# A change to a kernel

A Trainium2 kernel in raw Bass. Each change is traced through the code before it is run; then its result is given, and at the end why.

## The inputs

From the reference program:

~~~python
kernel_name = 'mk_gnn_ffn_d1_gnn_r32_29fac0'
~~~

The reference program's inputs, by name, type and shape:

~~~text
x: float32 [3125, 256]
src: int32 [50000]
dst: int32 [50000]
edge_weight: float32 [50000]
L0_gnn_W: float32 [256, 256]
L0_gnn_b: float32 [256]
L0_ffn_sW1: float32 [256, 256]
L0_ffn_sb1: float32 [256]
L0_ffn_sW2: float32 [256, 128]
L0_ffn_sb2: float32 [128]
L0_ffn_sW3: float32 [128, 256]
L0_ffn_sb3: float32 [256]
L0_ffn_eW1: float32 [4, 256, 128]
L0_ffn_eb1: float32 [4, 128]
L0_ffn_eW2: float32 [4, 128, 64]
L0_ffn_eb2: float32 [4, 64]
L0_ffn_eW3: float32 [4, 64, 256]
L0_ffn_eb3: float32 [4, 256]
L0_ffn_gW: float32 [256, 4]
L0_ffn_gb: float32 [4]
~~~

## The kernel

This version passes the check below.

~~~python
from contextlib import ExitStack
import concourse.bass as bass
from concourse import mybir
P = 128
F32 = mybir.dt.float32
BF16 = mybir.dt.bfloat16
I32 = mybir.dt.int32
ALU = mybir.AluOpType
ACT = mybir.ActivationFunctionType
AX_X = mybir.AxisListType.X
LN_EPS = 1e-5
N_NODES, N_EDGES, D = 3125, 50000, 256
KD = D // P
N_TILES = -(-N_NODES // P)
TAIL = N_NODES - (N_TILES - 1) * P
PAIR = 2 * P
N_PAIRS = N_NODES // PAIR
N_CHUNKS = -(-N_EDGES // P)
TAIL_EDGES = N_EDGES - (N_CHUNKS - 1) * P
STEP = 8
BATCH = 8
PER_PAIR = PAIR // STEP
BATCHES = PER_PAIR // BATCH
COLS = -(-N_CHUNKS // BATCH) * BATCH
MARGIN = 44
WINDOW = STEP + 2 * MARGIN
LAST_CHUNKS = N_CHUNKS - N_PAIRS * PER_PAIR
LOW = -(-MARGIN // STEP)
CARRY = STEP * (max(LOW, LAST_CHUNKS) - 1) + STEP + MARGIN
SUMS = PAIR + CARRY
E = 4
H1 = 6
GEN = 4
assert N_EDGES == N_NODES * P // STEP and COLS % GEN == 0 and SUMS <= 512
assert LOW < LAST_CHUNKS <= BATCH and CARRY >= TAIL
def build(nc, x, ends, ends_tail, wgt, wgt_tail, gnn_wt, gnn_b, sw1, ew1, b1,
          sw2, ew2, b2, sw3, ew3, b3, gate_w, gate_b, out, force_general=False):
    table = nc.dram_tensor("normalised_rows", [N_NODES, D], F32)
    with ExitStack() as ctx:
        def sb(name, shape, dt=F32):
            return ctx.enter_context(nc.sbuf_tensor(name, shape, dt))
        def bank(name):
            return ctx.enter_context(nc.psum_tensor(name, [P, 512], F32))
        def sem(name):
            return ctx.enter_context(nc.semaphore(name))
        x_sb = sb("x_sb", [P, N_TILES, D])
        xn_all = sb("xn_all", [P, N_TILES, D])
        stats0 = sb("stats0", [P, N_TILES, 6])
        mv0 = sb("mv0", [P, N_TILES, 2])
        std0 = sb("std0", [P, N_TILES])
        rstd0 = sb("rstd0", [P, N_TILES])
        row_stats = sb("row_stats", [P, PER_PAIR, 6])
        row_mv = sb("row_mv", [P, PER_PAIR, 2])
        row_std = sb("row_std", [P, PER_PAIR])
        row_rstd = sb("row_rstd", [P, PER_PAIR])
        row_shift = sb("row_shift", [P, PER_PAIR])
        shift0 = sb("shift0", [P, N_TILES])
        eps = sb("eps", [P, 1])
        ends_all = sb("ends_all", [P, COLS, 2], I32)
        src_all, dst_i = ends_all[:, :, 0], ends_all[:, :, 1]
        dst_f = sb("dst_f", [P, COLS])
        rel_all = sb("rel_all", [P, COLS])
        w_all = sb("w_all", [P, COLS])
        starts = sb("starts", [P, COLS])
        away = sb("away", [P, COLS])
        away_max = sb("away_max", [P, 1])
        farthest = sb("farthest", [1, 1])
        flag = sb("flag", [1, 1], I32)
        src_now = sb("src_now", [P, 2, PER_PAIR], I32)
        rel_now = sb("rel_now", [P, 2, PER_PAIR])
        w_now = sb("w_now", [P, 2, PER_PAIR])
        rows = sb("rows", [P, PER_PAIR, D])
        select = sb("select", [P, PER_PAIR, WINDOW])
        ident = sb("ident", [P, P])
        iota = sb("iota", [P, P])
        before = sb("before", [P, E, E])
        owner = sb("owner", [E + 1, 2, P])
        zero_l = sb("zero_l", [1, P], BF16)
        zero_r = sb("zero_r", [1, 512], BF16)
        gnn_wt_sb = sb("gnn_wt_sb", [P, KD, D])
        gnn_b_sb = sb("gnn_b_sb", [P, D])
        sw1_sb = sb("sw1_sb", [P, KD, D])
        ew1_sb = sb("ew1_sb", [P, KD, E, P])
        b1_sb = sb("b1_sb", [P, H1])
        sw2_sb = sb("sw2_sb", [P, KD, P])
        ew2_sb = sb("ew2_sb", [P, E, P])
        b2_sb = sb("b2_sb", [P, 3])
        sw3_sb = sb("sw3_sb", [P, D])
        ew3_sb = sb("ew3_sb", [P, 2, D])
        b3_sb = sb("b3_sb", [E + 1, D])
        gate_w_sb = sb("gate_w_sb", [P, KD, E])
        gate_b_sb = sb("gate_b_sb", [P, E])
        sums = [sb(f"sums{k}", [P, KD, SUMS]) for k in range(2)]
        x1 = sb("x1", [P, 2, D])
        stats = sb("stats", [P, 2, 6])
        mv = sb("mv", [P, 2, 2])
        std = sb("std", [P, 2])
        rstd = sb("rstd", [P, 2])
        xn = sb("xn", [P, 2, D])
        xt = sb("xt", [P, KD, PAIR])
        logit = sb("logit", [P, 2, E])
        top = sb("top", [P, 2])
        low = sb("low", [P, 2, E])
        ex = sb("ex", [P, 2, E])
        total = sb("total", [P, 2])
        inv = sb("inv", [P, 2])
        gate = sb("gate", [P, 2, E])
        gtop = sb("gtop", [P, 2])
        glow = sb("glow", [P, 2, E])
        gex = sb("gex", [P, 2, E])
        ahead = sb("ahead", [P, 2, E, E])
        tied = sb("tied", [P, 2, E, E])
        rank = sb("rank", [P, 2, E])
        kept = sb("kept", [P, 2, E])
        ktotal = sb("ktotal", [P, 2])
        kinv = sb("kinv", [P, 2])
        mix = sb("mix", [P, 2, E + 1])
        mix_t = sb("mix_t", [E + 1, PAIR])
        h1 = sb("h1", [P, H1, PAIR])
        h2 = sb("h2", [P, 3, PAIR])
        y = sb("y", [P, 2, D])
        agg_all = sb("agg_all", [P, KD, N_TILES * P])
        agg_ps = [ctx.enter_context(nc.psum_tensor(f"agg{k}_ps", [P, KD, 512], F32)) for k in range(2)]
        tok_ps = bank("tok_ps")
        mid_ps = bank("mid_ps")
        hid_ps = [bank(f"hid{k}_ps") for k in range(2)]
        experts2_ps, shared2_ps = hid_ps
        gen_select = select[:, :, :].rearrange("p j n -> p (j n)")[:, 0:GEN * P].rearrange(
            "p (j n) -> p j n", j=GEN)
        def by_half(t):
            return t[:, :].rearrange("p (k n) -> p k n", k=2)
        LG = 0
        MT = P
        s_x = [sem(f"s_x{g}") for g in range(7)]
        s_ends = sem("s_ends")
        s_edges = sem("s_edges")
        s_w = sem("s_w")
        s_pad = sem("s_pad")
        s_const = sem("s_const")
        s_stats0 = sem("s_stats0")
        s_var0 = sem("s_var0")
        s_std0 = sem("s_std0")
        s_rstd0 = sem("s_rstd0")
        s_shift0 = sem("s_shift0")
        s_normed = sem("s_normed")
        s_normed_v = sem("s_normed_v")
        s_row_stats = sem("s_row_stats")
        s_row_var = sem("s_row_var")
        s_row_std = sem("s_row_std")
        s_row_rstd = sem("s_row_rstd")
        s_row_shift = sem("s_row_shift")
        s_row_normed = sem("s_row_normed")
        s_edge = sem("s_edge")
        s_resid = sem("s_resid")
        s_table = sem("s_table")
        s_away = sem("s_away")
        s_away_t = sem("s_away_t")
        s_flag = sem("s_flag")
        s_src = sem("s_src")
        s_staged = sem("s_staged")
        s_rows = [sem(f"s_rows{j}") for j in range(PER_PAIR)]
        s_select = [sem(f"s_select{b}") for b in range(BATCHES)]
        s_used = [sem(f"s_used{b}") for b in range(BATCHES)]
        s_summed = sem("s_summed")
        s_copied = sem("s_copied")
        s_combined = sem("s_combined")
        steps_of_pair = (
            "lin x1 stats var std rstd xn turned xt logits h1a h1b h1 l2 h2 mix mix_turned spread mixt mixed end y "
            "logit top low ex total inv gate gtop ahead tied tied_before glow gex order rank kept "
            "ktotal kinv").split()
        s = {n: sem("ffn_" + n) for n in steps_of_pair}
        s_l1 = [sem(f"s_l1_{k}") for k in range(3)]
        s_held = {n: sem(f"s_held_{n}") for n in ("pool", "pe", "dve")}
        s_out = sem("s_out")
        s_gen_rows = [sem(f"s_gen_rows{j}") for j in range(GEN)]
        s_gen_idx = sem("s_gen_idx")
        s_gen_rel = sem("s_gen_rel")
        s_gen_sel = sem("s_gen_sel")
        s_gen_sum = sem("s_gen_sum")
        s_gen_add = sem("s_gen_add")
        groups = [(4 * g, 4) for g in range(6)] + [(N_TILES - 1, 1)]
        N_LOADS = 16
        block = ctx.enter_context(nc.Block())
        def tile_shape(tiles):
            return (2, P, PAIR) if tiles == 2 else (1, TAIL, TAIL)
        @block.sync
        def _(sp):
            sp.dma_start(ends_all[:, 0:N_CHUNKS - 1, :], ends).then_inc(s_ends, 16)
            sp.dma_start(w_all[:, 0:N_CHUNKS - 1], wgt).then_inc(s_edges, 16)
            for g, (t0, n) in enumerate(groups):
                if n == 4:
                    sp.dma_start(x_sb[:, t0:t0 + n, :],
                                 x[t0 * P:(t0 + n) * P, :].rearrange("(t p) d -> p t d", p=P)
                                 ).then_inc(s_x[g], 16)
                else:
                    sp.dma_start(x_sb[0:TAIL, t0, :], x[t0 * P:N_NODES, :]).then_inc(s_x[g], 16)
            for g, (t0, n) in enumerate(groups):
                sp.wait_ge(s_normed, g + 1)
                sp.wait_ge(s_normed_v, min(g + 1, 6))
                if n == 4:
                    sp.dma_start(table[t0 * P:(t0 + n) * P, :].rearrange("(t p) d -> p t d", p=P),
                                 xn_all[:, t0:t0 + n, :]).then_inc(s_table, 16)
                else:
                    sp.dma_start(table[t0 * P:N_NODES, :], xn_all[0:TAIL, t0, :]).then_inc(s_table, 16)
            def load(dst_ap, src_ap):
                sp.dma_start(dst_ap, src_ap).then_inc(s_w, 16)
            sp.wait_ge(s_pad, 6)
            load(gnn_b_sb[:, :], gnn_b.to_broadcast([P, D]))
            load(gnn_wt_sb[:, :, :], gnn_wt.rearrange("(k p) n -> p k n", p=P))
            load(gate_w_sb[:, :, :], gate_w.rearrange("(k p) n -> p k n", p=P))
            load(gate_b_sb[:, :], gate_b.to_broadcast([P, E]))
            load(sw1_sb[:, :, :], sw1.rearrange("(k p) n -> p k n", p=P))
            load(ew1_sb[:, :, :, :], ew1)
            for e in range(E):
                half = 64 * (e % 2)
                load(ew2_sb[:, e, half:half + 64], ew2[e])
            load(b1_sb[:, :], b1)
            load(sw2_sb[:, :, :], sw2.rearrange("(k p) n -> p k n", p=P))
            load(b2_sb[:, :], b2)
            load(sw3_sb[:, :], sw3)
            load(ew3_sb[:, :, :], ew3)
            load(b3_sb[:, :], b3)
            def store(q, tiles):
                sp.wait_ge(s["y"], q + 1)
                if tiles == 2:
                    sp.dma_start(out[bass.ds(q * PAIR, PAIR), :].rearrange("(t p) d -> p t d", p=P),
                                 y[:, :, :]).then_inc(s_out, 16)
                else:
                    sp.dma_start(out[N_PAIRS * PAIR:N_NODES, :], y[0:TAIL, 0, :]).then_inc(s_out, 16)
            with sp.Fori(0, N_PAIRS) as q:
                store(q, 2)
            store(N_PAIRS, 1)
            sp.wait_ge(s_out, 16 * (N_PAIRS + 1))
        @block.gpsimd
        def _(pool):
            pool.iota(starts[:, :], pattern=[[STEP, COLS]], base=-MARGIN, channel_multiplier=0,
                      allow_small_or_imprecise_dtypes=True).then_inc(s_const, 1)
            pool.iota(iota[:, :], pattern=[[1, P]], base=0, channel_multiplier=0,
                      allow_small_or_imprecise_dtypes=True).then_inc(s_const, 1)
            pool.memset(ident[:, :], 0.0).then_inc(s_const, 1)
            pool.memset(before[:, :, :], 1.0).then_inc(s_const, 1)
            pool.memset(owner[:, :, :], 1.0).then_inc(s_const, 1)
            pool.wait_ge(s_const, 5)
            pool.affine_select(out=ident[:, :], in_=ident[:, :], compare_op=ALU.not_equal, fill=1.0,
                               base=0, pattern=[[-1, P]], channel_multiplier=1).then_inc(s_const, 1)
            pool.affine_select(out=before[:, :, :], in_=before[:, :, :], compare_op=ALU.is_gt,
                               fill=0.0, base=0, pattern=[[1, E], [-1, E]],
                               channel_multiplier=0).then_inc(s_const, 1)
            pool.affine_select(out=owner[:, :, :], in_=owner[:, :, :], compare_op=ALU.is_ge,
                               fill=0.0, base=0, pattern=[[P, 2], [1, P]],
                               channel_multiplier=-64).then_inc(s_const, 1)
            pool.wait_ge(s_const, 8)
            pool.affine_select(out=owner[:, :, :], in_=owner[:, :, :], compare_op=ALU.is_ge,
                               fill=0.0, base=63, pattern=[[-P, 2], [-1, P]],
                               channel_multiplier=64).then_inc(s_const, 1)
            pool.wait_ge(s_src, 1)
            for j in range(PER_PAIR):
                pool.indirect_dma_start(
                    rows[:, j, :], None, x[:, :],
                    bass.IndirectOffsetOnAxis(ap=src_now[:, 0, j:j + 1], axis=0)
                ).then_inc(s_rows[j], 16)
            pool.wait_ge(s_table, 16 * len(groups))
            pool.wait_ge(s_flag, 1)
            def gather_pair(i, parity, chunks=PER_PAIR):
                pool.wait_ge(s_staged, i + 1)
                pool.sem_inc(s_held["pool"], 1)
                for j in range(chunks):
                    if j % BATCH == 0:
                        pool.wait_ge(s_used[j // BATCH], i)
                        pool.sem_inc(s_held["pool"], 1)
                    pool.indirect_dma_start(
                        rows[:, j, :], None, table[:, :],
                        bass.IndirectOffsetOnAxis(ap=src_now[:, parity, j:j + 1], axis=0)
                    ).then_inc(s_rows[j], 16)
            with pool.If(pool.value_load(flag[0:1, 0:1], min_val=0, max_val=1)):
                pool.wait_ge(s_row_normed, 1)
                with pool.Fori(0, COLS // GEN) as g:
                    pool.wait_ge(s_gen_idx, g + 1)
                    pool.sem_inc(s_held["pool"], 1)
                    for j in range(GEN):
                        pool.indirect_dma_start(
                            rows[:, j, :], None, table[:, :],
                            bass.IndirectOffsetOnAxis(ap=src_now[:, 1, j:j + 1], axis=0)
                        ).then_inc(s_gen_rows[j], 16)
            with pool.Else():
                gather_pair(1, 1)
                with pool.Fori(2, N_PAIRS, 2) as i:
                    gather_pair(i, 0)
                    gather_pair(i + 1, 1)
                gather_pair(N_PAIRS, 0, LAST_CHUNKS)
        @block.scalar
        def _(act):
            act.wait_ge(s_pad, 2)
            act.dma_start(ends_all[0:TAIL_EDGES, N_CHUNKS - 1:N_CHUNKS, :],
                          ends_tail).then_inc(s_edges, 16)
            act.dma_start(w_all[0:TAIL_EDGES, N_CHUNKS - 1:N_CHUNKS], wgt_tail).then_inc(s_edges, 16)
            act.wait_ge(s_pad, 7)
            for g, (t0, n) in enumerate(groups):
                r = P if n == 4 else TAIL
                act.wait_ge(s_var0, g + 1)
                act.activation(std0[0:r, t0:t0 + n], mv0[0:r, t0:t0 + n, 1], ACT.Sqrt,
                               bias=eps[0:r, :]).then_inc(s_std0, 1)
                act.wait_ge(s_shift0, g + 1)
                for t in range(t0, t0 + min(n, 3)):
                    last = act.activation(xn_all[0:r, t, :], x_sb[0:r, t, :], ACT.Identity,
                                          bias=shift0[0:r, t:t + 1], scale=rstd0[0:r, t:t + 1])
                last.then_inc(s_normed, 1)
            def normalise_rows(b):
                c = slice(b * BATCH, (b + 1) * BATCH)
                act.wait_ge(s_row_var, b + 1)
                act.activation(row_std[:, c], row_mv[:, c, 1], ACT.Sqrt,
                               bias=eps[:, :]).then_inc(s_row_std, 1)
                act.wait_ge(s_row_shift, b + 1)
                for j in range(b * BATCH, (b + 1) * BATCH):
                    last = act.activation(rows[:, j, :], rows[:, j, :], ACT.Identity,
                                          bias=row_shift[:, j:j + 1], scale=row_rstd[:, j:j + 1])
                last.then_inc(s_row_normed, 1)
            def copy_sums(q, parity):
                act.wait_ge(s_summed, q + 1)
                if not (isinstance(q, int) and q == 0):
                    act.wait_ge(s["lin"], q)
                act.activation(sums[parity][:, :, :], agg_ps[parity][:, :, 0:SUMS],
                               ACT.Copy).then_inc(s_copied, 1)
            def ffn(q, tiles):
                T, r, tok = tile_shape(tiles)
                first = isinstance(q, int) and q == 0
                n = q + 1
                act.wait_ge(s["var"], n)
                act.activation(std[0:r, 0:T], mv[0:r, 0:T, 1], ACT.Sqrt,
                               bias=eps[0:r, :]).then_inc(s["std"], 1)
                act.wait_ge(s["turned"], n)
                if not first:
                    act.wait_ge(s_l1[2], q)
                act.activation(xt[:, :, 0:tok], by_half(mid_ps)[:, :, 0:tok],
                               ACT.Copy).then_inc(s["xt"], 1)
                act.wait_ge(s["low"], n)
                act.activation(ex[0:r, 0:T, :], low[0:r, 0:T, :], ACT.Exp).then_inc(s["ex"], 1)
                if not first:
                    act.wait_ge(s["l2"], q)
                def relu1(k):
                    act.wait_ge(s_l1[k], n)
                    for m in (2 * k, 2 * k + 1):
                        last = act.activation(h1[:, m, 0:tok], by_half(hid_ps[k % 2])[:, m % 2, 0:tok],
                                              ACT.Relu, bias=b1_sb[:, m:m + 1])
                    last.then_inc(s[("h1a", "h1b", "h1")[k]], 1)
                relu1(0)
                act.wait_ge(s["glow"], n)
                act.activation(gex[0:r, 0:T, :], glow[0:r, 0:T, :], ACT.Exp).then_inc(s["gex"], 1)
                relu1(1)
                relu1(2)
                act.wait_ge(s["l2"], n)
                if not first:
                    act.wait_ge(s["end"], q)
                act.activation(h2[:, 0, 0:tok], shared2_ps[:, 0:tok], ACT.Relu, bias=b2_sb[:, 0:1])
                for k in range(2):
                    last = act.activation(h2[:, 1 + k, 0:tok], by_half(experts2_ps)[:, k, 0:tok],
                                          ACT.Relu, bias=b2_sb[:, 1 + k:2 + k])
                last.then_inc(s["h2"], 1)
            normalise_rows(0)
            act.wait_ge(s_flag, 1)
            with act.If(act.value_load(flag[0:1, 0:1], min_val=0, max_val=1)):
                ffn(0, 2)
                with act.Fori(1, N_PAIRS) as q:
                    ffn(q, 2)
                ffn(N_PAIRS, 1)
            with act.Else():
                for b in range(1, BATCHES):
                    normalise_rows(b)
                copy_sums(0, 0)
                ffn(0, 2)
                with act.Fori(1, N_PAIRS - 1, 2) as q:
                    copy_sums(q, 1)
                    ffn(q, 2)
                    copy_sums(q + 1, 0)
                    ffn(q + 1, 2)
                copy_sums(N_PAIRS - 1, 1)
                ffn(N_PAIRS - 1, 2)
                ffn(N_PAIRS, 1)
        @block.tensor
        def _(pe):
            pe.wait_ge(s_const, 9)
            pe.wait_ge(s_away, 1)
            pe.transpose(mid_ps[0:1, 0:P], away_max[:, :], ident[:, :]).then_inc(s_away_t, 1)
            pe.wait_ge(s_flag, 1)
            pe.wait_ge(s_pad, 7)
            def clear(parity):
                for k in range(KD):
                    pe.matmul(agg_ps[parity][:, k, 0:SUMS], zero_l[:, :], zero_r[:, 0:SUMS],
                              start=True, stop=False, skip_group_check=True)
            def add_chunk(j, parity, first_node):
                skip = max(-first_node, 0)
                for k in range(KD):
                    last = pe.matmul(agg_ps[parity][:, k, first_node + skip:first_node + WINDOW],
                                     rows[:, j, k * P:(k + 1) * P], select[:, j, skip:],
                                     start=False, stop=False, skip_group_check=True)
                return last
            def ffn(q, tiles, ready, sums_q):
                T, r, tok = tile_shape(tiles)
                first = isinstance(q, int) and q == 0
                n = q + 1
                def linear():
                    if first:
                        pe.wait_ge(s_w, 16 * N_LOADS)
                    pe.wait_ge(ready[0], ready[1])
                    if not first:
                        pe.wait_ge(s["y"], q)
                    for t in range(T):
                        for k in range(KD):
                            last = pe.matmul(tok_ps[0:r, t * D:(t + 1) * D],
                                             sums_q[:, k, t * P:t * P + r],
                                             gnn_wt_sb[:, k, :], start=(k == 0), stop=(k == KD - 1))
                    last.then_inc(s["lin"], 1)
                def turn():
                    pe.wait_ge(s["xn"], n)
                    if not first:
                        pe.wait_ge(s["mixt"], q)
                    for t in range(T):
                        for k in range(KD):
                            last = pe.transpose(mid_ps[:, k * PAIR + t * P:k * PAIR + t * P + r],
                                                xn[0:r, t, k * P:(k + 1) * P], ident[0:r, 0:r])
                    last.then_inc(s["turned"], 1)
                def logits():
                    pe.wait_ge(s["xt"], n)
                    for t in range(T):
                        for k in range(KD):
                            last = pe.matmul(mid_ps[0:r, LG + t * E:LG + (t + 1) * E],
                                             xt[:, k, t * P:t * P + r], gate_w_sb[:, k, :],
                                             start=(k == 0), stop=(k == KD - 1))
                    last.then_inc(s["logits"], 1)
                def layer1(b):
                    if b == 2:
                        pe.wait_ge(s["h1a"], n)
                    elif not first:
                        pe.wait_ge(s["h2"], q)
                    for m in (2 * b, 2 * b + 1):
                        for k in range(KD):
                            w = sw1_sb[:, k, m * P:(m + 1) * P] if m < 2 else ew1_sb[:, k, m - 2, :]
                            last = pe.matmul(by_half(hid_ps[b % 2])[:, m % 2, 0:tok], w, xt[:, k, 0:tok],
                                             start=(k == 0), stop=(k == KD - 1))
                    last.then_inc(s_l1[b], 1)
                def layer2():
                    pe.wait_ge(s["h1"], n)
                    for k in range(KD):
                        pe.matmul(shared2_ps[:, 0:tok], sw2_sb[:, k, :], h1[:, k, 0:tok],
                                  start=(k == 0), stop=(k == KD - 1))
                    for e in range(E):
                        last = pe.matmul(by_half(experts2_ps)[:, e // 2, 0:tok], ew2_sb[:, e, :],
                                         h1[:, 2 + e, 0:tok], start=(e % 2 == 0), stop=(e % 2 == 1))
                    last.then_inc(s["l2"], 1)
                def turn_gates():
                    pe.wait_ge(s["mix"], n)
                    for t in range(T):
                        last = pe.transpose(mid_ps[0:E + 1, MT + t * P:MT + t * P + r],
                                            mix[0:r, t, :], ident[0:r, 0:r])
                    last.then_inc(s["mix_turned"], 1)
                def spread():
                    pe.wait_ge(s["mixt"], n)
                    pe.wait_ge(s["x1"], n)
                    for k in range(2):
                        last = pe.matmul(by_half(tok_ps)[:, k, 0:tok], owner[:, k, :],
                                         mix_t[:, 0:tok], start=True, stop=True)
                    last.then_inc(s["spread"], 1)
                def layer3():
                    pe.wait_ge(s["mixed"], n)
                    for t in range(T):
                        o = tok_ps[0:r, t * D:(t + 1) * D]
                        c = slice(t * P, t * P + r)
                        pe.matmul(o, h2[:, 0, c], sw3_sb[:, :], start=True, stop=False)
                        for k in range(2):
                            pe.matmul(o, h2[:, 1 + k, c], ew3_sb[:, k, :], start=False, stop=False)
                        last = pe.matmul(o, mix_t[:, c], b3_sb[:, :], start=False, stop=True)
                    last.then_inc(s["end"], 1)
                return {LOW + 4: [linear], 15: [turn], 18: [logits, lambda: layer1(0)],
                        19: [lambda: layer1(1)], 20: [lambda: layer1(2)], 23: [layer2],
                        26: [turn_gates], 28: [spread], 31: [layer3]}
            def run(steps):
                for at in sorted(steps):
                    for step in steps[at]:
                        step()
            def pair(i, parity, chunks=PER_PAIR):
                first = isinstance(i, int) and i == 0
                steps = {}
                if not first:
                    alone = isinstance(i, int) and i == 1
                    steps = ffn(i - 1, 2, (s_copied, 1) if alone else (s_combined, i - 1),
                                sums[1 - parity])
                for j in range(chunks):
                    if j % BATCH == 0:
                        pe.wait_ge(s_select[j // BATCH], i + 1)
                    if not first:
                        pe.wait_ge(s_rows[j], 16 * (i + 1))
                    elif j % BATCH == 0:
                        pe.wait_ge(s_row_normed, j // BATCH + 1)
                    own = first or j >= LOW and chunks == PER_PAIR
                    last = add_chunk(j, parity if own else 1 - parity,
                                     STEP * j - MARGIN + (0 if own else PAIR))
                    if j % BATCH == BATCH - 1:
                        last.then_inc(s_used[j // BATCH], 1)
                    elif j == (LOW if chunks == PER_PAIR else chunks) - 1 and not first:
                        last.then_inc(s_summed, 1)
                    if j == 2 * BATCH and chunks == PER_PAIR:
                        if not first:
                            pe.wait_ge(s_copied, i)
                        clear(1 - parity)
                    for step in steps.pop(j, []):
                        step()
                run(steps)
            with pe.If(pe.value_load(flag[0:1, 0:1], min_val=0, max_val=1)):
                with pe.Fori(0, COLS // GEN) as g:
                    for j in range(GEN):
                        pe.wait_ge(s_gen_rows[j], 16 * (g + 1))
                    pe.sem_inc(s_held["pe"], 1)
                    with pe.Fori(0, N_TILES) as t:
                        step = g * N_TILES + t + 1
                        pe.wait_ge(s_gen_sel, step)
                        for k in range(KD):
                            for j in range(GEN):
                                last = pe.matmul(agg_ps[0][:, k, 0:P],
                                                 rows[:, j, k * P:(k + 1) * P],
                                                 gen_select[:, j, :],
                                                 start=(j == 0), stop=(j == GEN - 1))
                        last.then_inc(s_gen_sum, 1)
                run(ffn(0, 2, (s_combined, 1), sums[0]))
                with pe.Fori(1, N_PAIRS) as q:
                    run(ffn(q, 2, (s_combined, q + 1), sums[0]))
                run(ffn(N_PAIRS, 1, (s_combined, N_PAIRS + 1), sums[0]))
            with pe.Else():
                clear(0)
                pair(0, 0)
                pair(1, 1)
                with pe.Fori(2, N_PAIRS, 2) as i:
                    pair(i, 0)
                    pair(i + 1, 1)
                pair(N_PAIRS, 0, LAST_CHUNKS)
                run(ffn(N_PAIRS, 1, (s_copied, N_PAIRS), sums[1][:, :, PAIR:SUMS]))
        @block.vector
        def _(dve):
            dve.memset(ends_all[:, N_CHUNKS - 1:COLS, :], N_NODES - 1).then_inc(s_pad, 1)
            dve.memset(w_all[:, N_CHUNKS - 1:COLS], 0.0).then_inc(s_pad, 1)
            dve.memset(ew2_sb[:, :, :], 0.0).then_inc(s_pad, 1)
            dve.memset(zero_l[:, :], 0.0).then_inc(s_pad, 1)
            dve.memset(zero_r[:, :], 0.0).then_inc(s_pad, 1)
            dve.memset(mix[:, :, :], 1.0).then_inc(s_pad, 1)
            dve.memset(eps[:, :], LN_EPS).then_inc(s_pad, 1)
            def stage(i, parity, n=PER_PAIR):
                if not (isinstance(i, int) and i < 2):
                    dve.wait_ge(s_used[BATCHES - 1], i - 1)
                c = bass.ds(i * PER_PAIR, n)
                if not (isinstance(i, int) and i == 0):
                    dve.tensor_copy(src_now[:, parity, 0:n], src_all[:, c])
                dve.tensor_copy(rel_now[:, parity, 0:n], rel_all[:, c])
                dve.tensor_copy(w_now[:, parity, 0:n], w_all[:, c]).then_inc(s_staged, 1)
            def selectors(i, b, parity):
                if b == 0:
                    dve.wait_ge(s_staged, i + 1)
                if not (isinstance(i, int) and i == 0):
                    dve.wait_ge(s_used[b], i)
                for j in range(b * BATCH, (b + 1) * BATCH):
                    last = dve.tensor_scalar(select[:, j, :], iota[:, 0:WINDOW],
                                             rel_now[:, parity, j:j + 1], w_now[:, parity, j:j + 1],
                                             ALU.is_equal, ALU.mult)
                last.then_inc(s_select[b], 1)
            dve.wait_ge(s_ends, 16)
            dve.tensor_copy(src_now[:, 0, :], src_all[:, 0:PER_PAIR]).then_inc(s_src, 1)
            def statistics(g):
                t0, n = groups[g]
                r = P if n == 4 else TAIL
                dve.wait_ge(s_x[g], 16)
                for t in range(t0, t0 + n):
                    last = dve.bn_stats(stats0[0:r, t, :], x_sb[0:r, t, :])
                last.then_inc(s_stats0, 1)
                dve.wait_ge(s_stats0, g + 1)
                for t in range(t0, t0 + n):
                    last = dve.bn_aggr(mv0[0:r, t, :], stats0[0:r, t, :])
                last.then_inc(s_var0, 1)
            def reciprocals(g):
                t0, n = groups[g]
                r = P if n == 4 else TAIL
                dve.wait_ge(s_std0, g + 1)
                dve.reciprocal(rstd0[0:r, t0:t0 + n], std0[0:r, t0:t0 + n]).then_inc(s_rstd0, 1)
                dve.wait_ge(s_rstd0, g + 1)
                dve.scalar_tensor_tensor(out=shift0[0:r, t0:t0 + n], in0=mv0[0:r, t0:t0 + n, 0],
                                         scalar=-1.0, in1=rstd0[0:r, t0:t0 + n],
                                         op0=ALU.mult, op1=ALU.mult).then_inc(s_shift0, 1)
                if n == 4:
                    t = t0 + 3
                    dve.tensor_scalar(xn_all[:, t, :], x_sb[:, t, :], mv0[:, t, 0:1],
                                      rstd0[:, t:t + 1], ALU.subtract,
                                      ALU.mult).then_inc(s_normed_v, 1)
            def edge_tables():
                dve.wait_ge(s_edges, 16 * 3)
                dve.wait_ge(s_const, 9)
                dve.tensor_copy(dst_f[:, :], dst_i).then_inc(s_edge, 1)
                dve.wait_ge(s_edge, 1)
                dve.tensor_tensor(rel_all[:, :], dst_f[:, :], starts[:, :], ALU.subtract).then_inc(s_edge, 1)
                dve.wait_ge(s_edge, 2)
                dve.tensor_scalar(away[:, :], rel_all[:, :], (WINDOW - 1) / 2, None,
                                  ALU.subtract).then_inc(s_edge, 1)
                dve.wait_ge(s_edge, 3)
                dve.tensor_reduce(away_max[:, :], away[:, :], AX_X, ALU.max,
                                  apply_absolute_value=True).then_inc(s_away, 1)
            def choose_path():
                dve.wait_ge(s_away_t, 1)
                dve.tensor_reduce(farthest[:, :], mid_ps[0:1, 0:P], AX_X, ALU.max).then_inc(s_away, 1)
                dve.wait_ge(s_away, 2)
                dve.tensor_scalar(flag[:, :], farthest[:, :], -1.0 if force_general else WINDOW / 2, None,
                                  ALU.is_gt).then_inc(s_flag, 1)
            def row_statistics(b):
                c = slice(b * BATCH, (b + 1) * BATCH)
                for j in range(b * BATCH, (b + 1) * BATCH):
                    dve.wait_ge(s_rows[j], 16)
                    last = dve.bn_stats(row_stats[:, j, :], rows[:, j, :])
                last.then_inc(s_row_stats, 1)
                dve.wait_ge(s_row_stats, b + 1)
                for j in range(b * BATCH, (b + 1) * BATCH):
                    last = dve.bn_aggr(row_mv[:, j, :], row_stats[:, j, :])
                last.then_inc(s_row_var, 1)
                dve.wait_ge(s_row_std, b + 1)
                dve.reciprocal(row_rstd[:, c], row_std[:, c]).then_inc(s_row_rstd, 1)
                dve.wait_ge(s_row_rstd, b + 1)
                dve.scalar_tensor_tensor(out=row_shift[:, c], in0=row_mv[:, c, 0], scalar=-1.0,
                                         in1=row_rstd[:, c], op0=ALU.mult,
                                         op1=ALU.mult).then_inc(s_row_shift, 1)
            statistics(0)
            for g in range(1, len(groups)):
                statistics(g)
                reciprocals(g - 1)
            reciprocals(len(groups) - 1)
            edge_tables()
            stage(0, 0)
            selectors(0, 0, 0)
            row_statistics(0)
            choose_path()
            dve.wait_ge(s_flag, 1)
            def add_bias(q, tiles):
                if isinstance(q, int) and q == 0:
                    dve.wait_ge(s_w, 16 * N_LOADS)
                    dve.wait_ge(s_normed, len(groups))
                T, r, _ = tile_shape(tiles)
                xq = x_sb[0:r, bass.ds(q * 2, T), :]
                dve.tensor_tensor(xq, xq, gnn_b_sb[0:r, :].unsqueeze(1).to_broadcast([r, T, D]),
                                  ALU.add).then_inc(s_resid, 1)
            def ffn(q, tiles):
                T, r, tok = tile_shape(tiles)
                first = isinstance(q, int) and q == 0
                n = q + 1
                flat = "p t d -> p (t d)"
                def residual():
                    dve.wait_ge(s_resid, n)
                    dve.wait_ge(s["lin"], n)
                    if not first:
                        dve.wait_ge(s["y"], q)
                    dve.tensor_tensor(x1[0:r, 0:T, :], by_half(tok_ps)[0:r, 0:T, :],
                                      x_sb[0:r, bass.ds(q * 2, T), :], ALU.add).then_inc(s["x1"], 1)
                    dve.wait_ge(s["x1"], n)
                    for t in range(T):
                        last = dve.bn_stats(stats[0:r, t, :], x1[0:r, t, :])
                    last.then_inc(s["stats"], 1)
                    dve.wait_ge(s["stats"], n)
                    dve.sem_inc(s_held["dve"], 1)
                    for t in range(T):
                        last = dve.bn_aggr(mv[0:r, t, :], stats[0:r, t, :])
                    last.then_inc(s["var"], 1)
                    dve.wait_ge(s["std"], n)
                    dve.reciprocal(rstd[0:r, 0:T], std[0:r, 0:T]).then_inc(s["rstd"], 1)
                    dve.wait_ge(s["rstd"], n)
                    if not first:
                        dve.wait_ge(s["turned"], q)
                    for t in range(T):
                        last = dve.tensor_scalar(xn[0:r, t, :], x1[0:r, t, :], mv[0:r, t, 0:1],
                                                 rstd[0:r, t:t + 1], ALU.subtract, ALU.mult)
                    last.then_inc(s["xn"], 1)
                def route():
                    R = slice(0, r), slice(0, T)
                    each = [r, T, E]
                    two = [r, T, E, E]
                    def wide(v):
                        return v[R].unsqueeze(2).to_broadcast(each)
                    dve.wait_ge(s["logits"], n)
                    dve.tensor_tensor(logit[R], mid_ps[0:r, LG:LG + T * E].rearrange(
                        "p (t e) -> p t e", e=E), gate_b_sb[0:r, :].unsqueeze(1).to_broadcast(each),
                        ALU.add).then_inc(s["logit"], 1)
                    dve.wait_ge(s["logit"], n)
                    dve.tensor_reduce(top[R], logit[R], AX_X, ALU.max).then_inc(s["top"], 1)
                    dve.wait_ge(s["top"], n)
                    dve.tensor_tensor(low[R], logit[R], wide(top), ALU.subtract).then_inc(s["low"], 1)
                    dve.wait_ge(s["ex"], n)
                    dve.tensor_reduce(total[R], ex[R], AX_X, ALU.add).then_inc(s["total"], 1)
                    dve.wait_ge(s["total"], n)
                    dve.reciprocal(inv[R], total[R]).then_inc(s["inv"], 1)
                    dve.wait_ge(s["inv"], n)
                    dve.tensor_tensor(gate[R], ex[R], wide(inv), ALU.mult).then_inc(s["gate"], 1)
                    dve.wait_ge(s["gate"], n)
                    dve.tensor_reduce(gtop[R], gate[R], AX_X, ALU.max).then_inc(s["gtop"], 1)
                    a = gate[R].unsqueeze(3).to_broadcast(two)
                    b = gate[R].unsqueeze(2).to_broadcast(two)
                    dve.tensor_tensor(ahead[R], b, a, ALU.is_gt).then_inc(s["ahead"], 1)
                    dve.tensor_tensor(tied[R], b, a, ALU.is_equal).then_inc(s["tied"], 1)
                    dve.wait_ge(s["tied"], n)
                    dve.tensor_tensor(glow[R], gate[R], wide(gtop), ALU.subtract).then_inc(s["glow"], 1)
                    dve.tensor_tensor(tied[R], tied[R],
                                      before[0:r, :, :].unsqueeze(1).to_broadcast(two),
                                      ALU.mult).then_inc(s["tied_before"], 1)
                    dve.wait_ge(s["tied_before"], n)
                    dve.tensor_tensor(ahead[R], ahead[R], tied[R], ALU.add).then_inc(s["order"], 1)
                    dve.wait_ge(s["order"], n)
                    dve.tensor_reduce(rank[R], ahead[R], AX_X, ALU.add).then_inc(s["rank"], 1)
                    dve.wait_ge(s["rank"], n)
                    dve.wait_ge(s["gex"], n)
                    dve.scalar_tensor_tensor(out=kept[R], in0=rank[R], scalar=1.5, in1=gex[R],
                                             op0=ALU.is_lt, op1=ALU.mult).then_inc(s["kept"], 1)
                    dve.wait_ge(s["kept"], n)
                    dve.tensor_reduce(ktotal[R], kept[R], AX_X, ALU.add).then_inc(s["ktotal"], 1)
                    dve.wait_ge(s["ktotal"], n)
                    dve.reciprocal(kinv[R], ktotal[R]).then_inc(s["kinv"], 1)
                    dve.wait_ge(s["kinv"], n)
                    if not first:
                        dve.wait_ge(s["mix_turned"], q)
                    dve.tensor_tensor(mix[0:r, 0:T, 0:E], kept[R], wide(kinv),
                                      ALU.mult).then_inc(s["mix"], 1)
                def weigh():
                    dve.wait_ge(s["mix_turned"], n)
                    if not first:
                        dve.wait_ge(s["end"], q)
                    dve.tensor_copy(mix_t[:, 0:tok], mid_ps[0:E + 1, MT:MT + tok]).then_inc(s["mixt"], 1)
                    dve.wait_ge(s["h2"], n)
                    dve.wait_ge(s["spread"], n)
                    dve.tensor_tensor(h2[:, 1:3, 0:tok], h2[:, 1:3, 0:tok],
                                      by_half(tok_ps)[:, :, 0:tok], ALU.mult).then_inc(s["mixed"], 1)
                def finish():
                    dve.wait_ge(s["end"], n)
                    if not first:
                        dve.wait_ge(s_out, 16 * q)
                    dve.tensor_tensor(y[0:r, 0:T, :], by_half(tok_ps)[0:r, 0:T, :], x1[0:r, 0:T, :],
                                      ALU.add).then_inc(s["y"], 1)
                return {"residual": residual, "route": route, "weigh": weigh, "finish": finish}
            def pair(i, parity, next_n=PER_PAIR):
                first = isinstance(i, int) and i == 0
                if first:
                    stage(1, 1)
                    for b in range(1, BATCHES):
                        selectors(0, b, 0)
                        row_statistics(b)
                    selectors(1, 0, 1)
                    selectors(1, 1, 1)
                    add_bias(0, 2)
                    return
                steps = ffn(i - 1, 2)
                stage(i + 1, 1 - parity, next_n)
                selectors(i, 2, parity)
                if not (isinstance(i, int) and i == 1):
                    combine(i - 1, 1 - parity)
                steps["residual"]()
                selectors(i, 3, parity)
                steps["route"]()
                selectors(i + 1, 0, 1 - parity)
                if next_n == PER_PAIR:
                    selectors(i + 1, 1, 1 - parity)
                steps["weigh"]()
                add_bias(i, 2)
                steps["finish"]()
            def combine(q, parity):
                dve.wait_ge(s_copied, q + 1)
                begin = sums[parity][:, :, 0:CARRY]
                dve.tensor_tensor(begin, begin, sums[1 - parity][:, :, PAIR:SUMS],
                                  ALU.add).then_inc(s_combined, 1)
            def run(steps):
                for name in ("residual", "route", "weigh", "finish"):
                    steps[name]()
            def fetch_sums(q, n=PAIR):
                if not (isinstance(q, int) and q == 0):
                    dve.wait_ge(s["lin"], q)
                add_bias(q, 2 if n == PAIR else 1)
                dve.tensor_copy(sums[0][:, :, 0:n],
                                agg_all[:, :, bass.ds(q * PAIR, n)]).then_inc(s_combined, 1)
            with dve.If(dve.value_load(flag[0:1, 0:1], min_val=0, max_val=1)):
                dve.memset(agg_all[:, :, :], 0.0).then_inc(s_gen_add, 1)
                dve.wait_ge(s_select[0], 1)
                with dve.Fori(0, COLS // GEN) as g:
                    dve.wait_ge(s_gen_add, g * N_TILES + 1)
                    c = bass.ds(g * GEN, GEN)
                    dve.tensor_copy(w_now[:, 0, 0:GEN], w_all[:, c])
                    dve.tensor_copy(rel_now[:, 0, 0:GEN], dst_f[:, c]).then_inc(s_gen_rel, 1)
                    dve.tensor_copy(src_now[:, 1, 0:GEN], src_all[:, c]).then_inc(s_gen_idx, 1)
                    with dve.Fori(0, N_TILES) as t:
                        step = g * N_TILES + t + 1
                        dve.wait_ge(s_gen_rel, g * (N_TILES + 1) + t + 1)
                        dve.wait_ge(s_gen_add, step)
                        for j in range(GEN):
                            last = dve.tensor_scalar(gen_select[:, j, :], iota[:, :],
                                                     rel_now[:, 0, j:j + 1], w_now[:, 0, j:j + 1],
                                                     ALU.is_equal, ALU.mult)
                        last.then_inc(s_gen_sel, 1)
                        dve.wait_ge(s_gen_sel, step)
                        dve.tensor_scalar(rel_now[:, 0, 0:GEN], rel_now[:, 0, 0:GEN], float(P), None,
                                          ALU.subtract).then_inc(s_gen_rel, 1)
                        dve.wait_ge(s_gen_sum, step)
                        so_far = agg_all[:, :, bass.ds(t * P, P)]
                        dve.tensor_tensor(so_far, so_far,
                                          agg_ps[0][:, :, 0:P],
                                          ALU.add).then_inc(s_gen_add, 1)
                dve.wait_ge(s_gen_add, (COLS // GEN) * N_TILES + 1)
                fetch_sums(0)
                run(ffn(0, 2))
                with dve.Fori(1, N_PAIRS) as q:
                    fetch_sums(q)
                    run(ffn(q, 2))
                fetch_sums(N_PAIRS, TAIL)
                run(ffn(N_PAIRS, 1))
            with dve.Else():
                pair(0, 0)
                pair(1, 1)
                with dve.Fori(2, N_PAIRS - 2, 2) as i:
                    pair(i, 0)
                    pair(i + 1, 1)
                pair(N_PAIRS - 2, 0)
                pair(N_PAIRS - 1, 1, BATCH)
                add_bias(N_PAIRS, 1)
                combine(N_PAIRS - 1, 1)
                run(ffn(N_PAIRS - 1, 2))
                run(ffn(N_PAIRS, 1))
def kernel(x, src, dst, edge_weight, L0_gnn_W, L0_gnn_b, L0_ffn_sW1, L0_ffn_sb1, L0_ffn_sW2,
           L0_ffn_sb2, L0_ffn_sW3, L0_ffn_sb3, L0_ffn_eW1, L0_ffn_eb1, L0_ffn_eW2, L0_ffn_eb2,
           L0_ffn_eW3, L0_ffn_eb3, L0_ffn_gW, L0_ffn_gb):
    import numpy as np
    import concourse.bacc as bacc
    from concourse.bass_utils import run_bass_kernel_spmd
    def chunks(a):
        a = np.asarray(a)
        whole = (N_CHUNKS - 1) * P
        return a[:whole].reshape(N_CHUNKS - 1, P).T, a[whole:].reshape(TAIL_EDGES, 1)
    def row(a):
        return np.asarray(a).reshape(1, -1)
    ew1 = np.asarray(L0_ffn_eW1).reshape(E, KD, P, P).transpose(2, 1, 0, 3)
    ew3 = np.asarray(L0_ffn_eW3).reshape(2, P, D).transpose(1, 0, 2)
    b1 = np.concatenate([np.asarray(L0_ffn_sb1).reshape(2, P), np.asarray(L0_ffn_eb1)]).T
    b2 = np.concatenate([row(L0_ffn_sb2), np.asarray(L0_ffn_eb2).reshape(2, P)]).T
    b3 = np.concatenate([np.asarray(L0_ffn_eb3), row(L0_ffn_sb3)])
    ends = [np.stack(a, axis=2) for a in zip(chunks(src), chunks(dst))]
    laid = [x, *ends, *chunks(edge_weight), np.asarray(L0_gnn_W).T, row(L0_gnn_b),
            L0_ffn_sW1, ew1, b1, L0_ffn_sW2, L0_ffn_eW2, b2, L0_ffn_sW3, ew3, b3, L0_ffn_gW,
            row(L0_ffn_gb)]
    names = ["x", "ends", "ends_tail", "wgt", "wgt_tail", "gnn_wt", "gnn_b", "sw1",
             "ew1", "b1", "sw2", "ew2", "b2", "sw3", "ew3", "b3", "gate_w", "gate_b"]
    nc = bacc.Bacc("TRN2", target_bir_lowering=False, num_devices=1)
    arrays, args = {}, []
    for name, a in zip(names, laid):
        a = np.ascontiguousarray(a)
        arrays[f"in_{name}"] = a
        args.append(nc.dram_tensor(f"in_{name}", a.shape, mybir.dt.from_np(a.dtype),
                                   kind="ExternalInput").ap())
    out = nc.dram_tensor("out", (N_NODES, D), F32, kind="ExternalOutput").ap()
    build(nc, *args, out)
    return run_bass_kernel_spmd(nc, [arrays], core_ids=[0]).results[0]["out"]
~~~

## The check

Each version is built for the chip and then run in the instruction-level simulator with its race detector on. The run must end, and the outputs must be finite and agree with the reference within bounds. A version can fail by a data race, a semaphore race, a deadlock, NaN or inf, wrong values, a read of memory that it has not written, or a refusal by the build. The simulator fills memory that was never written with NaN and refuses most reads of bytes that still belong to an earlier tile.

## Change 1, to the kernel above

~~~diff
--- before.py
+++ after.py
@@ -179,6 +179,7 @@
         s_gen_sum = sem("s_gen_sum")
         s_gen_add = sem("s_gen_add")
         groups = [(4 * g, 4) for g in range(6)] + [(N_TILES - 1, 1)]
+        ROWS_AFTER = 3
         N_LOADS = 16
         block = ctx.enter_context(nc.Block())
         def tile_shape(tiles):
@@ -295,6 +296,16 @@
                           ends_tail).then_inc(s_edges, 16)
             act.dma_start(w_all[0:TAIL_EDGES, N_CHUNKS - 1:N_CHUNKS], wgt_tail).then_inc(s_edges, 16)
             act.wait_ge(s_pad, 7)
+            def normalise_rows(b):
+                c = slice(b * BATCH, (b + 1) * BATCH)
+                act.wait_ge(s_row_var, b + 1)
+                act.activation(row_std[:, c], row_mv[:, c, 1], ACT.Sqrt,
+                               bias=eps[:, :]).then_inc(s_row_std, 1)
+                act.wait_ge(s_row_shift, b + 1)
+                for j in range(b * BATCH, (b + 1) * BATCH):
+                    last = act.activation(rows[:, j, :], rows[:, j, :], ACT.Identity,
+                                          bias=row_shift[:, j:j + 1], scale=row_rstd[:, j:j + 1])
+                last.then_inc(s_row_normed, 1)
             for g, (t0, n) in enumerate(groups):
                 r = P if n == 4 else TAIL
                 act.wait_ge(s_var0, g + 1)
@@ -305,16 +316,8 @@
                     last = act.activation(xn_all[0:r, t, :], x_sb[0:r, t, :], ACT.Identity,
                                           bias=shift0[0:r, t:t + 1], scale=rstd0[0:r, t:t + 1])
                 last.then_inc(s_normed, 1)
-            def normalise_rows(b):
-                c = slice(b * BATCH, (b + 1) * BATCH)
-                act.wait_ge(s_row_var, b + 1)
-                act.activation(row_std[:, c], row_mv[:, c, 1], ACT.Sqrt,
-                               bias=eps[:, :]).then_inc(s_row_std, 1)
-                act.wait_ge(s_row_shift, b + 1)
-                for j in range(b * BATCH, (b + 1) * BATCH):
-                    last = act.activation(rows[:, j, :], rows[:, j, :], ACT.Identity,
-                                          bias=row_shift[:, j:j + 1], scale=row_rstd[:, j:j + 1])
-                last.then_inc(s_row_normed, 1)
+                if g == ROWS_AFTER - 1:
+                    normalise_rows(0)
             def copy_sums(q, parity):
                 act.wait_ge(s_summed, q + 1)
                 if not (isinstance(q, int) and q == 0):
@@ -356,7 +359,6 @@
                     last = act.activation(h2[:, 1 + k, 0:tok], by_half(experts2_ps)[:, k, 0:tok],
                                           ACT.Relu, bias=b2_sb[:, 1 + k:2 + k])
                 last.then_inc(s["h2"], 1)
-            normalise_rows(0)
             act.wait_ge(s_flag, 1)
             with act.If(act.value_load(flag[0:1, 0:1], min_val=0, max_val=1)):
                 ffn(0, 2)
@@ -625,12 +627,13 @@
             for g in range(1, len(groups)):
                 statistics(g)
                 reciprocals(g - 1)
+                if g == ROWS_AFTER:
+                    edge_tables()
+                    stage(0, 0)
+                    selectors(0, 0, 0)
+                    row_statistics(0)
+                    choose_path()
             reciprocals(len(groups) - 1)
-            edge_tables()
-            stage(0, 0)
-            selectors(0, 0, 0)
-            row_statistics(0)
-            choose_path()
             dve.wait_ge(s_flag, 1)
             def add_bias(q, tiles):
                 if isinstance(q, int) and q == 0:
~~~

### Trace

1. The diff, hunk by hunk.
 - Constant `ROWS_AFTER = 3` is added beside `groups`.
 - Scalar: the definition of `normalise_rows` moves above the group loop.
 - Scalar: `normalise_rows(0)` is called inside the loop after group 2 (`g == ROWS_AFTER - 1`). It touches `row_std`, `row_mv`, `row_rstd`, `row_shift`, `rows` 0..7, `s_row_var`, `s_row_std`, `s_row_shift`, `s_row_normed`.
 - Scalar: the old call before `act.wait_ge(s_flag, 1)` goes.
 - Vector: `edge_tables`, `stage(0, 0)`, `selectors(0, 0, 0)`, `row_statistics(0)`, `choose_path` move from after `reciprocals(6)` to after `reciprocals(2)`. They touch `s_edges`, `s_const`, `s_edge`, `s_rows[0..7]`, `s_away`, `s_away_t`, `s_staged`, `s_select[0]`, `s_row_*`, `s_flag` and `mid_ps`.

2. Python scope. `normalise_rows` uses its own `c`, `j`, `last`; the loop's `last.then_inc(s_normed, 1)` runs before the call. `ROWS_AFTER` is set in `build` before the blocks. The vector functions are all defined before `statistics(0)`. Nothing is unbound, and `g`, `t0`, `n` are not disturbed.

3. Vector order by hand: statistics(0); statistics(1), reciprocals(0); statistics(2), reciprocals(1); statistics(3), reciprocals(2); the moved five; statistics(4), reciprocals(3); statistics(5), reciprocals(4); statistics(6), reciprocals(5); reciprocals(6). Scalar order: groups 0, 1, 2; rows batch 0; groups 3 to 6.

4. Do the two queues wait on each other for ever? Scalar group 2 needs `s_var0` 3, from statistics(2), and `s_shift0` 3, from reciprocals(2). The latter needs `s_std0` 3, which scalar group 2 issues before waiting for the shift. Scalar then waits for `s_row_var` 1. Vector reaches `row_statistics(0)` without needing scalar's group 3: bn_stats, bn_aggr give `s_row_var` 1, then `s_row_std` 1 comes from scalar, then `s_row_shift` 1 from vector, then scalar normalises rows. Vector's reciprocals(3) needs `s_std0` 4, which scalar gives once rows are done, with `s_var0` 4 already reached. The last trip, reciprocals(6), needs `s_std0` 7 with `s_var0` 7 given. The order matches at both positions.

5. Outside producers of the moved waits.
 - `s_edges` 48: one load from sync, issued at its start, and two from scalar behind only `s_pad` 2.
 - `s_const` 9: gpsimd, with no wait on vector before it.
 - `s_rows[0..7]` 16: gathers of `x` behind `s_src` 1, which vector increments before statistics(0). They stand before gpsimd's `s_table` wait for 112, so the table stores that now finish later cannot block them.
 - `s_away_t` 1: tensor waits only for `s_const` 9 and `s_away` 1, the latter from `edge_tables`.
 - `s_x[3]` 16: sync issues every x load before its first `s_normed` wait. No cycle passes through these.

6. Data of the moved vector work. `dst_f` reads `ends_all`: the whole columns arrived under `s_ends` 16, the tail under `s_edges` 48, and the padding memset precedes the tail loads through `s_pad` 2. `rel_all` is written at `s_edge` 2, which `edge_tables` waits for before `stage` reads it. `w_now` reads `w_all`, under `s_edges` again. `selectors` waits for `s_staged` 1. Every wait travelled inside its function, so no removed block left a wait behind.

7. Data of the moved scalar work. `eps` is covered by `act.wait_ge(s_pad, 7)`, before the loop. `row_mv` is covered by `s_row_var` 1; `row_shift` and, through its own `s_row_rstd` wait, `row_rstd` by `s_row_shift` 1. Can scalar overwrite `rows` while bn_stats reads it? Vector waits for `s_row_stats` 1 before bn_aggr, so `s_row_var` comes after those reads. The gathers landed too, since vector waited for the full 16 on each; the Trainium skill's DMA page says the full increment means that all data has landed.

8. `s_flag` now rises before groups 3 to 6 are finished. Who took more from it than the flag?
 - Gpsimd waits for `s_table` 112 first, so every table row is stored before `table` is gathered.
 - Scalar waits for it after its whole loop.
 - Vector reaches its branch after reciprocals(6), by program order.
 - Tensor is the one engine that really starts early.

9. Tensor's early work. It needs `s_pad` 7 for `zero_l`, `zero_r`; `clear(0)` writes `agg_ps[0]`, which nobody else touches then. `pair(0, 0)` takes chunks 0..7 under `s_select[0]` 1 and `s_row_normed` 1, both complete at that point. At j = 8 it waits for `s_select[1]` 1 and `s_row_normed` 2, produced inside the branches by vector's pair(0) and scalar's `normalise_rows(1)`. The clear of `agg_ps[1]` at j = 16 is also tensor only. `mid_ps` was read by `choose_path` before the flag, and tensor writes it again only much later; no bank meets two engines.

10. Earlier `s_used[0]` 1: gpsimd's `gather_pair(1, 1)` still needs `s_staged` 2 and `s_table` 112 as well, and vector's `selectors(1, 0, 1)` waits for `s_used[0]` 1. Counts are equal to before: each `s_row_*` takes one increment per batch in order 0, 1, 2, 3, and scalar's b = 1 still waits for 2.

11. `x_sb` and `add_bias(0, 2)`: `rows` statistics no longer lie between reciprocals(6) and it. Scalar's reads of tiles are closed by `s_normed` 7. Vector's own tile reads in reciprocals(5) precede the `s_rstd0` 7 wait on the same strict FIFO engine, and `pair(0)` still has three `row_statistics` with waits before the add. The groups 3 to 6 use disjoint columns of `stats0`, `mv0`, `std0`, `rstd0`, `shift0` from anything moved.

12. General path, if the flag is 1: gpsimd waits for `s_row_normed` 1 before replacing `rows` 0..3, vector for `s_select[0]` 1, scalar enters after all groups. Tensor waits for `s_gen_rows` and `s_gen_sel`. Still ordered.

13. Space, operands and arithmetic are unchanged, since only positions moved. The riskiest new access is tensor reading `rows` and `select` while vector and scalar still work on groups 3 to 6; `pe.wait_ge(s_row_normed, j // BATCH + 1)` with `pe.wait_ge(s_select[j // BATCH], i + 1)` closes it. The mutual wait in step 4 is the other danger, and the matching positions 2 and 3 satisfy it. The forecast is a pass.

Verdict before the run: it passes the check (chance of passing: 95 in 100).

### Result

The version passed the check.

## Why change 1 passed

A near version deadlocked:

~~~text
DeadlockException: Deadlock detected!
simulate(): machine quiescent with 29 timeline(s) still parked — deadlock:
  core 0 I-1960: parked on SemWait { wait: SyncWait { sync_type: semaphore, id: 121, ant_name: Some("s_row_std"), wait_mode: sem_ge_imm, wait_value: Some(1), wait_reg: None }, receive_overhead_ns: 7 }
  core 0 I-232: parked on SemWait { wait: SyncWait { sync_type: semaphore, id: 127, ant_name: Some("s_table"), wait_mode: sem_ge_imm, wait_value: Some(112), wait_reg: None }, receive_overhead_ns: 8 }
[cut]
~~~

From that version to this one:

~~~diff
--- before.py
+++ after.py
@@ -317,5 +317,5 @@
                                           bias=shift0[0:r, t:t + 1], scale=rstd0[0:r, t:t + 1])
                 last.then_inc(s_normed, 1)
-                if g == ROWS_AFTER:
+                if g == ROWS_AFTER - 1:
                     normalise_rows(0)
             def copy_sums(q, parity):
~~~

The easiest place to break is the handshake between the vector and scalar queues. Vector runs `row_statistics(0)` after `reciprocals(2)` and before `reciprocals(3)`, and inside it waits for `s_row_std` 1, which only scalar's `normalise_rows(0)` gives. Scalar must therefore reach that call without needing anything from `reciprocals(3)`. With `if g == ROWS_AFTER - 1:` it calls after group 2, whose last need is `s_shift0` 3 from `reciprocals(2)`, already issued.

The near version had `if g == ROWS_AFTER:`. Scalar then had to finish group 3 first, which waits for `s_shift0` 4. That increment stands in `reciprocals(3)`, behind vector's wait for `s_row_std` 1. Each queue waited for the other. The message names the vector side, `s_row_std` with value 1. The scalar wait lies in the cut part, but the code fixes it. The parked wait for `s_table` 112 is likely a consequence, since the later row groups were never normalised and so never stored.

The rule comes from the code: every wait inside the moved block that the other engine meets must be met by work that its queue reaches without needing anything this engine issues after that wait. The other waits moved together with their functions, and `s_table`, `s_row_normed` and `s_select` guard what the earlier flag releases.

On a chip. No chip run of this version is shown, and a pass in the simulator leaves that open.

The trace in hindsight. The forecast was right. Step 4 decided it: it paired scalar group 2 with `reciprocals(2)` and showed that `s_row_std` 1 comes before any need of `reciprocals(3)`. Step 11 is false where it says "`rows` statistics no longer lie between reciprocals(6) and it": only `row_statistics(0)` moved, and `row_statistics(b)` for b = 1, 2, 3 still stands between, as the same step says later. Step 9 is false where it says that both counts are complete when tensor starts: `choose_path` does not wait for `s_row_normed`, so the flag may rise while scalar still normalises `rows` 0..7. Tensor's own wait for `s_row_normed` 1 is what orders its reads. The result settles, in the simulator, the outside waits of step 5. Which branch ran depends on the flag, and no printed result shows its value: the early chunks of step 9 are settled only if it was 0, and the general path of step 12 only if it was 1.

To carry over. When a block in which two in-order engines wait on each other is moved into a software-pipelined loop, run both queues in order and check that each engine reaches its half before it needs anything the other issues after its own half. An offset of one group between the two positions can close a cycle.
